# A change to a kernel

A Trainium2 kernel in Tile for eight cores. Each change is traced through the code before it is run; then its result is given, and at the end why.

## The inputs

From the reference program:

~~~python
kernel_name = 'mk_adaln_d1_jaxref_r4_3e44fa'
_drawn_inputs = setup_float32
def setup_float32(seed: int=0):
    np.random.seed(seed)
    _w = jnp.asarray
    def _L0_attn_setup():
        import jax, jax.numpy as jnp
        import numpy as np
        DIM = 256
        HEADS = 16
        HEAD_DIM = DIM // HEADS
        ROPE_BASE = 500000.0
        SCALE = HEAD_DIM ** (-0.5)
        def _rope_cos_sin(T, dtype=jnp.float32):
            inv_freq = 1.0 / ROPE_BASE ** (jnp.arange(0, HEAD_DIM, 2, dtype=jnp.float32) / HEAD_DIM)
            t = jnp.arange(T, dtype=jnp.float32)
            freqs = t[:, None] * inv_freq[None, :]
            emb = jnp.concatenate([freqs, freqs], axis=-1)
            return (jnp.cos(emb).astype(dtype), jnp.sin(emb).astype(dtype))
        def _rotate_half(x):
            x1, x2 = jnp.split(x, 2, axis=-1)
            return jnp.concatenate([-x2, x1], axis=-1)
        def _apply_rope(x, cos, sin):
            return x * cos + _rotate_half(x) * sin
        key = jax.random.key(0)
        k1, k2, k3 = jax.random.split(key, 3)
        B, T = (4, 1024)
        x = jax.random.normal(k1, (B, T, DIM), dtype=jnp.float32)
        W_qkv = jax.random.normal(k2, (DIM, 3 * DIM), dtype=jnp.float32) * DIM ** (-0.5)
        W_out = jax.random.normal(k3, (DIM, DIM), dtype=jnp.float32) * DIM ** (-0.5)
        return {'x': x, 'W_qkv': W_qkv, 'W_out': W_out}
    _L0_attn_in = _L0_attn_setup()
    def _L0_ffn_setup():
        import jax, jax.numpy as jnp
        import numpy as np
        E = 8
        K = 2
        CF = 1.25
        key = jax.random.key(0)
        kx, kr, kg, ku, kd = jax.random.split(key, 5)
        D, F = (256, 1024)
        x = jax.random.normal(kx, (4, 512, D), dtype=jnp.float32)
        router_w = 0.02 * jax.random.normal(kr, (E, D), dtype=jnp.float32)
        wg = jax.random.normal(kg, (E, D, F), dtype=jnp.float32) / np.sqrt(D)
        wu = jax.random.normal(ku, (E, D, F), dtype=jnp.float32) / np.sqrt(D)
        wd = jax.random.normal(kd, (E, F, D), dtype=jnp.float32) / np.sqrt(F)
        return {'x': x, 'router_w': router_w, 'wg': wg, 'wu': wu, 'wd': wd}
    _L0_ffn_in = _L0_ffn_setup()
    _L0_c = _w((lambda *s: np.random.randn(*s).astype(np.float32) * 0.05)(2, 256))
    _L0_wmod = _w((lambda *s: np.random.randn(*s).astype(np.float32) * 0.05)(256, 6 * 256) * 256 ** (-0.5))
    _d = {'L0_attn_x': _L0_attn_in['x'], 'L0_attn_W_qkv': _L0_attn_in['W_qkv'], 'L0_attn_W_out': _L0_attn_in['W_out'], 'L0_ffn_router_w': _L0_ffn_in['router_w'], 'L0_ffn_wg': _L0_ffn_in['wg'], 'L0_ffn_wu': _L0_ffn_in['wu'], 'L0_ffn_wd': _L0_ffn_in['wd'], 'L0_c': _L0_c, 'L0_wmod': _L0_wmod}
    _x0 = _d['L0_attn_x']
    _d['L0_attn_x'] = jax.random.normal(jax.random.fold_in(jax.random.key(0), 1), (2, 2048, 256), dtype=_x0.dtype)
    del _x0
    return _d
def setup_float32(seed=0):
    import zlib
    import numpy as np
    out = dict(_drawn_inputs(seed))
    spreads = {}
    factors = {'L0_attn_W_qkv': 7.195, 'L0_attn_W_out': 6.558}
    for name, (base, spread) in spreads.items():
        noise = np.random.default_rng([zlib.crc32(name.encode()), seed]).standard_normal(out[name].shape)
        drawn = base * np.exp(spread * noise) if base else spread * noise
        out[name] = jnp.asarray(drawn.astype(out[name].dtype))
    for name, factor in factors.items():
        out[name] = (out[name] * factor).astype(out[name].dtype)
    return out
def setup_inputs():
    return {k: jnp.asarray(v).astype(jnp.bfloat16) for k, v in setup_float32(0).items()}
~~~

## The kernel

This version passes the check below.

~~~python
import numpy as np
import ml_dtypes
import concourse.bass as bass
from concourse import mybir
from concourse.libnrt import CoreAddress, get_dma_mask_from_physical, logical_to_physical_core_id
BF = mybir.dt.bfloat16
F32 = mybir.dt.float32
U32 = mybir.dt.uint32
I32 = mybir.dt.int32
I16 = mybir.dt.int16
AF = mybir.ActivationFunctionType
ALU = mybir.AluOpType
AX = mybir.AxisListType
G8 = [list(range(8))]
CORES = ("core_a", "core_b", "hbm")
CAP = 640
NTH = 16
NPASS = 5
BIG = 1024.0
TILE_ORDER = "slots are in tile order: a later chunk has no row of an exchanged tile, or the repair runs"
INC0 = 3 * 16 + 4 * 8
def input_shard_spec():
    return {
        "L0_attn_x": ("core_a", ("core_b", "hbm"), None),
        "L0_c": ("core_a", None),
        "L0_ffn_wg": (CORES, None, None),
        "L0_ffn_wu": (CORES, None, None),
        "L0_ffn_wd": (CORES, None, None),
    }
def _const_bf():
    p = np.arange(128)
    ident = np.eye(128)
    upper = (p[:, None] < p[None, :]).astype(np.float64)
    ones = np.ones((128, 128))
    blk = (p[:, None] // 16 == p[None, :] // 16).astype(np.float64)
    iota = np.broadcast_to(p[None, :], (128, 128))
    return np.concatenate([ident, upper, ones, blk, iota], 1).astype(ml_dtypes.bfloat16)
def _const_f32():
    p = np.arange(128)
    ident = np.eye(128)
    prow = p[:, None].astype(np.float64)
    thr = np.broadcast_to(np.arange(1, NTH + 1)[None, :], (128, NTH))
    i8 = np.broadcast_to(np.arange(8)[None, :], (128, 8))
    i5 = np.broadcast_to(np.arange(5)[None, :], (128, 5))
    c1 = np.broadcast_to((np.arange(8)[None, :] * 4 + np.arange(4)[:, None] + 1).reshape(1, 32), (128, 32))
    neg = np.full((128, 4), -0.5)
    return np.concatenate([ident, prow, thr, i8, i5, c1, neg], 1).astype(np.float32)
def _const_core():
    inv = (1.0 / 500000.0 ** (np.arange(0, 16, 2, dtype=np.float32) / np.float32(16))).astype(np.float32)
    t = np.arange(2048, dtype=np.float32)
    fr = t[:, None] * inv[None, :]
    emb = np.concatenate([fr, fr], 1).astype(np.float32)
    cos, sin = np.cos(emb), np.sin(emb).copy()
    sin[:, :8] *= -1.0
    bf, f = [], []
    for r in range(8):
        b = (r % 4) * 512
        c, s = cos[b:b + 512], sin[b:b + 512]
        ctok = c.reshape(4, 128, 16).transpose(1, 0, 2).reshape(128, 64)
        stok = s.reshape(4, 128, 16).transpose(1, 0, 2).reshape(128, 64)
        cT = np.tile(c.T, (8, 1)) * 0.25
        sT = np.tile(s.T, (8, 1)) * 0.25
        bf.append(np.concatenate([ctok, stok, cT, sT], 1))
        f.append(np.broadcast_to((np.arange(8) // 4 == r // 4).astype(np.float32)[None], (128, 8)))
    return np.concatenate(bf, 0).astype(ml_dtypes.bfloat16), np.concatenate(f, 0).astype(np.float32)
def kernel(tc, ins, outs):
    nc = tc.nc
    V, S, P, T = nc.vector, nc.scalar, nc.gpsimd, nc.tensor
    out = outs[0]
    cbf_d = nc.inline_tensor(_const_bf(), "cbf")
    cf_d = nc.inline_tensor(_const_f32(), "cf32")
    kb, kf = _const_core()
    ccb_d = nc.inline_tensor(kb, "ccb")
    ccf_d = nc.inline_tensor(kf, "ccf")
    hall = nc.dram_tensor("hall", [4096, 256], BF)
    part = nc.dram_tensor("part", [4096, 256], BF)
    pool_cm = tc.sbuf_pool(name="sb", bufs=1)
    ps_cm = tc.psum_pool(name="ps", bufs=8)
    with pool_cm as sb, ps_cm as ps:
        def st(shape, dt, name, bufs=None):
            return sb.tile(shape, dt, name=name) if bufs is None else sb.tile(shape, dt, name=name, bufs=bufs)
        def bank(dt=F32, n=512):
            return ps.tile([128, n], dt, tag="bk", name="bk")
        x = st([128, 4, 256], BF, "x")
        nc.sync.dma_start(out=x[:], in_=ins["L0_attn_x"][0].rearrange("(t p) d -> p t d", p=128))
        cT = st([128, 2], BF, "cT")
        nc.scalar.dma_start(out=cT[:], in_=ins["L0_c"][0].rearrange("(k p) -> p k", p=128))
        S.preload_act_table_set("natural_log_exp_and_others")
        wmod = st([128, 2, 1536], BF, "wmod")
        wmod_v = ins["L0_wmod"].rearrange("(k p) n -> p k n", p=128)
        nc.sync.dma_start(out=wmod[:, :, 0:512], in_=wmod_v[:, :, 0:512])
        cbf = st([128, 640], BF, "cbf_s")
        nc.sync.dma_start(out=cbf[:], in_=cbf_d[:, :])
        wqkv = st([128, 2, 768], BF, "wqkv")
        wqkv_v = ins["L0_attn_W_qkv"].rearrange("(k p) n -> p k n", p=128)
        nc.sync.dma_start(out=wqkv[:, :, 256:768], in_=wqkv_v[:, :, 256:768])
        nc.sync.dma_start(out=wqkv[:, :, 0:256], in_=wqkv_v[:, :, 0:256])
        pid = nc.sync.partition_id()
        ccb = st([128, 1152], BF, "ccb_s")
        nc.sync.dma_start(out=ccb[:], in_=ccb_d[bass.ds(pid * 128, 128), :])
        ccf = st([128, 8], F32, "ccf_s")
        nc.sync.dma_start(out=ccf[:], in_=ccf_d[bass.ds(pid * 128, 128), :])
        cf = st([128, 194], F32, "cf_s")
        nc.sync.dma_start(out=cf[:], in_=cf_d[:, :])
        nc.sync.dma_start(out=wmod[:, :, 512:1536], in_=wmod_v[:, :, 512:1536])
        wo = st([128, 2, 256], BF, "wo")
        nc.sync.dma_start(out=wo[:], in_=ins["L0_attn_W_out"].rearrange("(k p) n -> p k n", p=128))
        rw = st([8, 256], BF, "rw")
        nc.sync.dma_start(out=rw[:], in_=ins["L0_ffn_router_w"][:, :])
        wg = st([128, 2, 1024], BF, "wg")
        nc.sync.dma_start(out=wg[:], in_=ins["L0_ffn_wg"][0].rearrange("(k p) n -> p k n", p=128))
        wu = st([128, 2, 1024], BF, "wu")
        nc.sync.dma_start(out=wu[:], in_=ins["L0_ffn_wu"][0].rearrange("(k p) n -> p k n", p=128))
        wd = st([128, 8, 256], BF, "wd")
        nc.sync.dma_start(out=wd[:], in_=ins["L0_ffn_wd"][0].rearrange("(k p) n -> p k n", p=128))
        ident, upper, ones, blk, iota = (cbf[:, i * 128:(i + 1) * 128] for i in range(5))
        identf = cf[:, 0:128]
        prow = cf[:, 128:129]
        thr_m = cf[:, 129:145]
        i8 = cf[:, 145:153]
        i5 = cf[:, 153:158]
        c1 = cf[:, 158:190]
        cosk = ccb[:, 0:64].rearrange("p (t d) -> p t d", t=4)
        sink = ccb[:, 64:128].rearrange("p (t d) -> p t d", t=4)
        cosq = ccb[:, 128:640]
        sinq = ccb[:, 640:1152]
        order = tc.manual_schedule(engines={mybir.EngineType.PE, mybir.EngineType.Activation, mybir.EngineType.DVE})
        order.__enter__()
        pidv = nc.vector.snap(nc.vector.partition_id() & 4)
        wz = st([128, 512], BF, "wz")
        V.memset(wz[:], 0.0)
        def warm(n, src=None):
            pw = bank()
            for _ in range(n):
                T.matmul(pw[:], wz[:, 0:128], wz[:] if src is None else src, start=True, stop=True)
        warm(10)
        epsb = st([128, 1], F32, "epsb")
        V.memset(epsb[:], 1e-5)
        tiny = st([128, 1], F32, "tiny")
        V.memset(tiny[:], 1e-37)
        th = st([128, 2], F32, "th")
        stt1 = st([128, 4, 6], F32, "stt1")
        mv1 = st([128, 4, 2], F32, "mv1")
        rs1 = st([128, 4], F32, "rs1")
        xn = st([128, 4, 256], BF, "xn")
        def stats1(t):
            V.bn_stats(stt1[:, t, :], x[:, t, :])
            V.bn_aggr(mv1[:, t, :], stt1[:, t, :])
        def rstd1(h):
            hs = slice(2 * h, 2 * h + 2)
            S.activation(rs1[:, hs], mv1[:, hs, 1], AF.Ln, bias=epsb[:])
            S.activation(rs1[:, hs], rs1[:, hs], AF.Exp, scale=-0.5)
        V.tensor_scalar(th[:], cT[:], -1.0, 80.0, op0=ALU.mult, op1=ALU.min)
        S.activation(th[:], th[:], AF.Exp)
        S.activation(th[:], th[:], AF.Ln, bias=1.0)
        S.activation(th[:], th[:], AF.Exp, scale=-1.0)
        stats1(0)
        stats1(1)
        rstd1(0)
        sil = st([128, 2], F32, "sil")
        hl = st([128, 2, 2], BF, "hl")
        V.tensor_tensor(sil[:], th[:], cT[:], op=ALU.mult)
        V.bn_stats(stt1[:, 2, :], x[:, 2, :])
        V.tensor_copy(hl[:, :, 0], sil[:])
        V.bn_aggr(mv1[:, 2, :], stt1[:, 2, :])
        V.tensor_tensor(hl[:, :, 1], sil[:], hl[:, :, 0], op=ALU.subtract)
        stats1(3)
        rstd1(1)
        srep = st([128, 4, 128], BF, "srep")
        P.tensor_copy(srep[:], hl[:].rearrange("p k h -> p (k h)").unsqueeze(2).to_broadcast([128, 4, 128]))
        def mod_T(mT, cols):
            for i, c in enumerate(cols):
                for k in range(2):
                    for h in range(2):
                        T.matmul(mT[:, i:i + 1], wmod[:, k, c:c + 128], hl[:, k, h:h + 1], start=(k + h == 0), stop=(k + h == 2))
        mT = bank()
        mod_T(mT, (0, 128, 256, 384))
        modc = st([128, 8], F32, "modc")
        for t in range(2):
            V.tensor_scalar(xn[:, t, :], x[:, t, :], mv1[:, t, 0:1], rs1[:, t:t + 1], op0=ALU.subtract, op1=ALU.mult)
        V.tensor_copy(modc[:, 0:2], mT[:, 0:2])
        V.tensor_scalar(modc[:, 2:4], mT[:, 2:4], 1.0, None, op0=ALU.add)
        for t in range(2, 4):
            V.tensor_scalar(xn[:, t, :], x[:, t, :], mv1[:, t, 0:1], rs1[:, t:t + 1], op0=ALU.subtract, op1=ALU.mult)
        hT = st([128, 2, 512], BF, "hT")
        for hf in range(2):
            pt = [bank(BF, 1024), bank(BF, 1024)]
            cs = slice(hf * 256, hf * 256 + 256)
            for k in range(2):
                for u in range(2):
                    T.transpose(pt[k][:, u * 128:(u + 1) * 128], xn[:, 2 * hf + u, k * 128:(k + 1) * 128], ident)
            V.tensor_scalar(hT[:, 0, cs], pt[0][:, 0:256], modc[:, 2:3], modc[:, 0:1], op0=ALU.mult, op1=ALU.add)
            S.activation(hT[:, 1, cs], pt[1][:, 0:256], AF.Identity, scale=modc[:, 3:4], bias=modc[:, 1:2])
        wqs = st([128, 2, 256], BF, "wqs")
        w3 = wqkv[:, :, 0:256].rearrange("p k (h d) -> p k h d", d=16)
        o3 = wqs[:].rearrange("p k (h d) -> p k h d", d=16)
        P.tensor_copy(o3[:, :, :, 0:8], w3[:, :, :, 8:16])
        P.tensor_copy(o3[:, :, :, 8:16], w3[:, :, :, 0:8])
        ksb = st([128, 4, 256], BF, "ksb")
        vsb = st([128, 4, 2, 132], BF, "vsb")
        P.memset(vsb[:, :, :, 128:129], 1.0)
        pks = []
        for t in range(4):
            pk = bank()
            for k in range(2):
                T.matmul(pk[:], hT[:, k, t * 128:(t + 1) * 128], wqkv[:, k, 256:768], start=(k == 0), stop=(k == 1))
            pks.append(pk)
        vv = [pk[:, 256:512].rearrange("p (g c) -> p g c", g=2) for pk in pks]
        S.copy(ksb[:, 0, :], pks[0][:, 0:256])
        V.tensor_copy(vsb[:, 0, :, 0:128], vv[0])
        S.copy(ksb[:, 1, :], pks[1][:, 0:256])
        S.copy(vsb[:, 1, :, 0:128], vv[1])
        for t in (2, 3):
            S.copy(ksb[:, t, :], pks[t][:, 0:256])
        for t in (2, 3):
            S.copy(vsb[:, t, :, 0:128], vv[t])
        qf = st([128, 2, 512], BF, "qf")
        qa = st([128, 2, 512], BF, "qa")
        qb = st([128, 2, 512], BF, "qb")
        qt = st([128, 2, 512], BF, "qt")
        pqs = []
        for g in range(2):
            pr = bank()
            for k in range(2):
                T.matmul(pr[:], wqs[:, k, g * 128:(g + 1) * 128], hT[:, k, :], start=(k == 0), stop=(k == 1))
            pq = bank()
            for k in range(2):
                T.matmul(pq[:], wqkv[:, k, g * 128:(g + 1) * 128], hT[:, k, :], start=(k == 0), stop=(k == 1))
            pqs.append((pq, pr))
        mT2 = bank()
        mod_T(mT2, (768, 896, 1024, 1152))
        pg = bank()
        for i, c in enumerate((512, 1280)):
            n = 0
            for k in range(2):
                for h in range(2):
                    T.matmul(pg[:, i * 256:(i + 1) * 256], srep[:, k * 2 + h, :], wmod[:, k, c:c + 256], start=(n == 0), stop=(n == 3))
                    n += 1
        kt1 = st([128, 4, 256], BF, "kt1")
        kt2 = st([128, 4, 256], BF, "kt2")
        kft = st([128, 4, 256], BF, "kft")
        def krope(u):
            us = slice(2 * u, 2 * u + 2)
            k4 = ksb[:, us, :].rearrange("p t (h d) -> p t h d", d=16)
            a4 = kt1[:, us, :].rearrange("p t (h d) -> p t h d", d=16)
            b4 = kt2[:, us, :].rearrange("p t (h d) -> p t h d", d=16)
            V.tensor_tensor(b4[:, :, :, 0:8], k4[:, :, :, 8:16], sink[:, us, 0:8].unsqueeze(2).to_broadcast([128, 2, 16, 8]), op=ALU.mult)
            V.tensor_tensor(b4[:, :, :, 8:16], k4[:, :, :, 0:8], sink[:, us, 8:16].unsqueeze(2).to_broadcast([128, 2, 16, 8]), op=ALU.mult)
            V.tensor_tensor(a4, k4, cosk[:, us, :].unsqueeze(2).to_broadcast([128, 2, 16, 16]), op=ALU.mult)
            V.tensor_tensor(kt1[:, us, :], kt1[:, us, :], kt2[:, us, :], op=ALU.add)
            V.tensor_scalar(kt2[:, us, :], kt1[:, us, :], 0.0, None, op0=ALU.min)
        def kexp(u):
            us = slice(2 * u, 2 * u + 2)
            S.activation(kt2[:, us, :], kt2[:, us, :], AF.Exp)
        def kmax(u):
            us = slice(2 * u, 2 * u + 2)
            V.tensor_scalar(kt1[:, us, :], kt1[:, us, :], 0.0, None, op0=ALU.max)
        def kfeat(u):
            us = slice(2 * u, 2 * u + 2)
            V.tensor_tensor(kft[:, us, :], kt1[:, us, :], kt2[:, us, :], op=ALU.add)
        krope(0)
        kexp(0)
        krope(1)
        S.copy(qb[:, 0, :], pqs[0][1][:])
        kexp(1)
        kmax(0)
        kmax(1)
        kfeat(0)
        kfeat(1)
        S.copy(qa[:, 0, :], pqs[0][0][:])
        S.copy(qb[:, 1, :], pqs[1][1][:])
        S.copy(qa[:, 1, :], pqs[1][0][:])
        V.tensor_tensor(qa[:, 0, :], qa[:, 0, :], cosq, op=ALU.mult)
        for g in range(2):
            P.tensor_tensor(qb[:, g, :], qb[:, g, :], sinq, op=ALU.mult)
        kvc = st([128, 2, 17], F32, "kvc")
        kvm = st([128, 2, 128], F32, "kvm")
        pvs = [bank(), bank()]
        for t in range(4):
            for g in range(2):
                T.matmul(pvs[g][:, 0:129], kft[:, t, g * 128:(g + 1) * 128], vsb[:, t, g, 0:129], start=(t == 0), stop=(t == 3))
        pm = bank()
        for i, c in enumerate((768, 1024)):
            for k in range(2):
                T.matmul(pm[:, i * 256:(i + 1) * 256], srep[:, k * 2, :], wmod[:, k, c:c + 256], start=(k == 0), stop=(k == 1))
        for g in range(2):
            V.tensor_tensor(kvm[:, g, :], pvs[g][:, 0:128], blk, op=ALU.mult)
            S.copy(kvc[:, g, 16:17], pvs[g][:, 128:129])
        V.tensor_reduce(kvc[:, :, 0:16], kvm[:].rearrange("p g (h v) -> p g v h", v=16), axis=AX.X, op=ALU.add)
        kvr = st([128, 8, 34], F32, "kvr")
        with tc.collective(replica_groups=G8, shared_outs=[kvr[:]], sems=1, stream="kv") as cc:
            inc = cc.remote_dma_broadcast_einops(kvr[:], kvc[:].rearrange("p g f -> p (g f)"), remote_sem=cc.sems[0], repeat="R p f -> S p R f")
            cc.wait_inc(cc.sems[0], inc, acquire=[kvr[:]])
        pgs = st([128, 512], F32, "pgs")
        gab = st([128, 512], F32, "gab")
        S.activation(pgs[:], pg[:], AF.Sign, bias=tiny[:])
        S.activation(gab[:], pg[:], AF.Abs)
        V.tensor_tensor(qa[:, 1, :], qa[:, 1, :], cosq, op=ALU.mult)
        for g in range(2):
            V.tensor_tensor(qa[:, g, :], qa[:, g, :], qb[:, g, :], op=ALU.add)
            V.tensor_scalar(qt[:, g, :], qa[:, g, :], 0.0, None, op0=ALU.min)
            S.activation(qt[:, g, :], qt[:, g, :], AF.Exp)
        V.scalar_tensor_tensor(gab[:, 0:256], gab[:, 0:256], 0.25, pgs[:, 0:256], op0=ALU.max, op1=ALU.mult)
        wog = st([128, 2, 256], BF, "wog")
        P.tensor_tensor(wog[:], wo[:], gab[:, 0:256].unsqueeze(1).to_broadcast([128, 2, 256]), op=ALU.mult)
        kvs = st([128, 2, 17], F32, "kvs")
        V.tensor_reduce(kvs[:].rearrange("p g f -> p (g f)"), kvr[:, bass.ds(pidv, 4), :].rearrange("p r f -> p f r"), axis=AX.X, op=ALU.add)
        warm(4, qt[:, 0, :])
        warm(2, qt[:, 1, :])
        for g in range(2):
            V.tensor_scalar(qa[:, g, :], qa[:, g, :], 0.0, None, op0=ALU.max)
        V.tensor_tensor(qf[:, 0, :], qa[:, 0, :], qt[:, 0, :], op=ALU.add)
        bdk = st([128, 2, 128], BF, "bdk")
        bds = st([128, 2, 8], BF, "bds")
        V.tensor_tensor(bds[:], kvs[:, :, 16:17].to_broadcast([128, 2, 8]), blk[:, 0:128:16].unsqueeze(1).to_broadcast([128, 2, 8]), op=ALU.mult)
        V.tensor_tensor(qf[:, 1, :], qa[:, 1, :], qt[:, 1, :], op=ALU.add)
        for g in range(2):
            V.tensor_tensor(bdk[:, g, :].rearrange("p (h v) -> p h v", v=16), kvs[:, g, 0:16].unsqueeze(1).to_broadcast([128, 8, 16]),
                            blk.rearrange("p (h v) -> p h v", v=16), op=ALU.mult)
        warm(2, qf[:, 0, :])
        S.copy(modc[:, 4:6], mT2[:, 0:2])
        S.activation(modc[:, 6:8], mT2[:, 2:4], AF.Identity, bias=1.0)
        rT = st([128, 2, 8], BF, "rT")
        rTs = st([128, 2, 8], BF, "rTs")
        pr_ = bank(BF, 1024)
        for k in range(2):
            T.transpose(pr_[:, k * 8:(k + 1) * 8], rw[:, k * 128:(k + 1) * 128], ident[0:8, 0:8])
        S.copy(rT[:], pr_[:, 0:16].rearrange("p (k e) -> p k e", k=2))
        for k in range(2):
            S.mul(rTs[:, k, :], pr_[:, k * 8:(k + 1) * 8], modc[:, 6 + k:7 + k])
        sbr = st([128, 2, 128], BF, "sbr")
        P.tensor_copy(sbr[:], modc[:, 4:6].unsqueeze(2).to_broadcast([128, 2, 128]))
        sbbc = st([128, 256], BF, "sbbc")
        cbbc = st([128, 256], BF, "cbbc")
        sbbc0 = st([128, 1], F32, "sbbc0")
        S.copy(sbbc[:], pm[:, 0:256])
        S.activation(cbbc[:], pm[:, 256:512], AF.Identity, bias=1.0)
        S.copy(sbbc0[:], pm[:, 0:1])
        P.tensor_scalar(gab[:, 256:512], gab[:, 256:512], 0.25, None, op0=ALU.max)
        P.tensor_tensor(gab[:, 256:512], gab[:, 256:512], pgs[:, 256:512], op=ALU.mult)
        zt = st([128, 8, 256], BF, "zt")
        P.memset(zt[:, 1:8, :], 0.0)
        P.memset(zt[:, 0, 8:256], 0.0)
        P.tensor_scalar(zt[:, 0, 0:8], kvr[:, :, 0], 0.0, None, op0=ALU.mult)
        part_z = part[:, :].rearrange("(j p a) d -> j p a d", p=128, a=8)
        for j in range(4):
            nc.sync.dma_start(out=part_z[j], in_=zt[:])
        pas = []
        def pa(t):
            return pas[t][:, 0:256]
        pd = bank()
        for t in range(4):
            for g in range(2):
                T.matmul(pd[:, t * 16 + g * 8:t * 16 + g * 8 + 8], qf[:, g, t * 128:(t + 1) * 128], bds[:, g, :], start=True, stop=True)
        pns = [bank(), bank()]
        def pn(t):
            return pns[t // 2][:, (t % 2) * 256:(t % 2) * 256 + 256]
        for t in range(4):
            for g in range(2):
                T.matmul(pn(t)[:, g * 128:(g + 1) * 128], qf[:, g, t * 128:(t + 1) * 128], bdk[:, g, :], start=True, stop=True)
        rden = st([128, 64], F32, "rden")
        V.tensor_scalar(rden[:], pd[:, 0:64], 1e-6, None, op0=ALU.max)
        V.reciprocal(rden[:], rden[:])
        warm(1)
        o_ = st([128, 4, 256], BF, "o_")
        oT = st([128, 4, 2, 128], BF, "oT")
        x1 = st([128, 4, 256], F32, "x1")
        stt2 = st([128, 4, 6], F32, "stt2")
        mv2 = st([128, 4, 2], F32, "mv2")
        rs2 = st([128, 4], F32, "rs2")
        h2n = st([128, 4, 256], BF, "h2n")
        h2b = st([128, 4, 256], BF, "h2b")
        h2T = st([128, 4, 2, 128], BF, "h2T")
        for t in range(4):
            V.tensor_tensor(o_[:, t, :].rearrange("p (h v) -> p h v", v=16), pn(t).rearrange("p (h v) -> p h v", v=16),
                            rden[:, t * 16:(t + 1) * 16].unsqueeze(2).to_broadcast([128, 16, 16]), op=ALU.mult)
        def oTr(t):
            pt = bank(BF, 1024)
            for g in range(2):
                T.transpose(pt[:, g * 128:(g + 1) * 128], o_[:, t, g * 128:(g + 1) * 128], ident)
            S.copy(oT[:, t].rearrange("p g c -> p (g c)"), pt[:, 0:256])
        def wout(t):
            pas.append(bank())
            T.matmul(pa(t), ident, x[:, t, :], start=True, stop=False)
            for g in range(2):
                T.matmul(pa(t), oT[:, t, g, :], wog[:, g, :], start=False, stop=(g == 1))
        oTr(0)
        oTr(1)
        wout(0)
        oTr(2)
        wout(1)
        oTr(3)
        wout(2)
        wout(3)
        pbr = bank()
        for k in range(2):
            T.matmul(pbr[:, 0:8], sbr[:, k, :], rT[:, k, :], start=(k == 0), stop=(k == 1))
        tie = st([128, 8], F32, "tie")
        brs = st([128, 8], F32, "brs")
        P.tensor_scalar(tie[:], i8, -1e-6, None, op0=ALU.mult)
        def stats2(t):
            V.bn_stats(stt2[:, t, :], pa(t))
            V.bn_aggr(mv2[:, t, :], stt2[:, t, :])
        def rstd2(h):
            hs = slice(2 * h, 2 * h + 2)
            S.activation(rs2[:, hs], mv2[:, hs, 1], AF.Ln, bias=epsb[:])
            S.activation(rs2[:, hs], rs2[:, hs], AF.Exp, scale=-0.5)
        def norm2(t):
            V.tensor_scalar(h2n[:, t, :], x1[:, t, :], mv2[:, t, 0:1], rs2[:, t:t + 1], op0=ALU.subtract, op1=ALU.mult)
        pl = bank()
        def router(t):
            pt = bank(BF, 1024)
            for k in range(2):
                T.transpose(pt[:, k * 128:(k + 1) * 128], h2n[:, t, k * 128:(k + 1) * 128], ident)
            return pt
        def logits(t):
            for k in range(2):
                T.matmul(pl[:, t * 8:(t + 1) * 8], h2T[:, t, k, :], rTs[:, k, :], start=(k == 0), stop=(k == 1))
        def hcopy(t, pt):
            S.copy(h2T[:, t].rearrange("p k c -> p (k c)"), pt[:, 0:256])
        stats2(0)
        S.copy(x1[:, 0, :], pa(0))
        stats2(1)
        S.copy(x1[:, 1, :], pa(1))
        rstd2(0)
        stats2(2)
        S.copy(x1[:, 2, :], pa(2))
        norm2(0)
        stats2(3)
        S.copy(x1[:, 3, :], pa(3))
        rstd2(1)
        norm2(1)
        S.copy(brs[:], pbr[:, 0:8])
        P.tensor_tensor(tie[:], tie[:], brs[:], op=ALU.add)
        pt0 = router(0)
        hcopy(0, pt0)
        pt1 = router(1)
        norm2(2)
        hcopy(1, pt1)
        pt2 = router(2)
        norm2(3)
        hcopy(2, pt2)
        logits(0)
        pt3 = router(3)
        logits(1)
        logits(2)
        V.tensor_copy(h2T[:, 3].rearrange("p k c -> p (k c)"), pt3[:, 0:256])
        logits(3)
        lg = st([128, 4, 8], F32, "lg")
        V.tensor_tensor(lg[:], pl[:, 0:32].rearrange("p (t e) -> p t e", t=4), tie[:].unsqueeze(1).to_broadcast([128, 4, 8]), op=ALU.add)
        mx = st([128, 4, 8], F32, "mx")
        for t in range(4):
            V.max(mx[:, t, :], lg[:, t, :])
        ex = st([128, 4, 8], F32, "ex")
        V.tensor_tensor(ex[:], lg[:], mx[:, :, 0:1].to_broadcast([128, 4, 8]), op=ALU.subtract)
        S.activation(ex[:], ex[:], AF.Exp)
        msk = st([128, 4, 8], F32, "msk")
        V.tensor_tensor(msk[:], lg[:], mx[:, :, 1:2].to_broadcast([128, 4, 8]), op=ALU.is_ge)
        V.tensor_tensor(msk[:], msk[:], ex[:], op=ALU.mult)
        den = st([128, 4], F32, "den")
        V.tensor_reduce(den[:], ex[:], axis=AX.X, op=ALU.add)
        p12 = st([128, 4], F32, "p12")
        V.tensor_reduce(p12[:], msk[:], axis=AX.X, op=ALU.add)
        V.scalar_tensor_tensor(den[:], den[:], 1e-6, p12[:], op0=ALU.mult, op1=ALU.add)
        V.reciprocal(den[:], den[:])
        wsel = st([128, 8, 4], F32, "wsel")
        V.tensor_tensor(wsel[:].rearrange("p e t -> p t e"), msk[:], den[:].unsqueeze(2).to_broadcast([128, 4, 8]), op=ALU.mult)
        w_r = st([128, 8, 4], F32, "w_r")
        with tc.collective(replica_groups=G8, shared_outs=[w_r[:]], sems=1, stream="w") as cc:
            inc = cc.remote_dma_broadcast_einops(w_r[:], wsel[:], remote_sem=cc.sems[0], rearrange="R p S f -> S p R f")
            cc.wait_inc(cc.sems[0], inc, acquire=[w_r[:]])
        order.__exit__(None, None, None)
        iotax = st([128, 128, 32], BF, "iotax")
        z0 = st([128, 1], F32, "z0")
        P.tensor_scalar(z0[:], w_r[:, 0, 0:1], 0.0, None, op0=ALU.mult)
        for cq in range(4):
            S.activation(iotax[:, :, cq * 8:cq * 8 + 8], iota.unsqueeze(2).to_broadcast([128, 128, 8]), AF.Identity, bias=z0[:])
        ev = st([128, 4, 8, 256], BF, "ev")
        i5x = st([128, 5, 32], BF, "i5x")
        P.tensor_copy(i5x[:], i5.unsqueeze(2).to_broadcast([128, 5, 32]))
        scn = st([128, 65], F32, "scn")
        zer = st([128, 64], F32, "zer")
        P.memset(zer[:], 0.0)
        P.memset(scn[:, 0:1], 0.0)
        P.tensor_tensor(h2b[:], h2n[:], cbbc[:].unsqueeze(1).to_broadcast([128, 4, 256]), op=ALU.mult)
        P.tensor_tensor(h2b[:, :, 1:256], h2b[:, :, 1:256], sbbc[:, 1:256].unsqueeze(1).to_broadcast([128, 4, 255]), op=ALU.add)
        sb0 = st([128, 1], F32, "sb0")
        P.tensor_scalar(sb0[:], w_r[:, 0, 0:1], 0.0, sbbc0[:], op0=ALU.mult, op1=ALU.add)
        P.tensor_scalar(h2b[:, :, 0], h2b[:, :, 0], sb0[:], None, op0=ALU.add)
        with tc.collective(replica_groups=G8, shared_outs=[hall[:, :]], sems=1, stream="h") as cc:
            inc = cc.remote_dma_broadcast_einops(hall[:, :], h2b[:], remote_sem=cc.sems[0], repeat="R p t d -> S (R t p) d")
            cc.wait_inc(cc.sems[0], inc, acquire=[hall[:, :]])
        wf = w_r[:].rearrange("p r t -> p (r t)")
        base = st([128, 4, 32], BF, "base")
        P.tensor_scalar(base[:, 0, :], prow.to_broadcast([128, 32]), -128.0, None, op0=ALU.add)
        P.tensor_copy(base[:, 1, :], c1)
        wt = w_r[:].rearrange("p r t -> p t r")
        b4 = base[:].rearrange("p a (t r) -> p a t r", t=4)
        V.tensor_copy(b4[:, 2], wt)
        V.tensor_tensor(b4[:, 3], wt, b4[:, 2], op=ALU.subtract)
        thr = st([128, NTH], F32, "thr", 2)
        lo = st([128, 1], F32, "lo", 2)
        V.memset(lo[:], 1e-30)
        step = 1.0 / NTH
        V.tensor_scalar(thr[:], thr_m, step, None, op0=ALU.mult)
        wb = wf.unsqueeze(2).to_broadcast([128, 32, NTH])
        for i in range(NPASS):
            cmp_ = st([128, 32, NTH], BF, "cmp", 2)
            pc = bank()
            for eng, j0, j1 in ((V, 0, 20), (V, 20, 32)):
                eng.tensor_tensor(cmp_[:, j0:j1, :], wb[:, j0:j1, :], thr[:].unsqueeze(1).to_broadcast([128, j1 - j0, NTH]), op=ALU.is_ge)
            for j in range(8):
                T.matmul(pc[:, 0:4 * NTH], ones, cmp_[:, 4 * j:4 * j + 4, :].rearrange("p a b -> p (a b)"), start=(j == 0), stop=(j == 7))
            last = i == NPASS - 1
            prep = st([128, NTH], F32, "prep", 2)
            if last:
                V.tensor_scalar(prep[:, 0:1], lo[:], step, None, op0=ALU.add)
            else:
                V.tensor_scalar(prep[:], thr_m, step / NTH, lo[:], op0=ALU.mult, op1=ALU.add)
            cnt = st([128, NTH], F32, "cnt", 2)
            V.tensor_reduce(cnt[:], pc[:, 0:4 * NTH].rearrange("p (a b) -> p b a", b=NTH), axis=AX.X, op=ALU.add)
            kj = st([128, NTH], F32, "kj", 2)
            kk = st([128, 1], F32, "kk", 2)
            V.tensor_scalar(kj[:], cnt[:], float(CAP) + 0.5, 0.0, op0=ALU.is_gt, op1=ALU.add, accum_out=kk[:])
            lo_n = st([128, 1], F32, "lo", 2)
            if last:
                hi_ = st([128, 1], F32, "hi_")
                V.scalar_tensor_tensor(hi_[:], kk[:], step, prep[:, 0:1], op0=ALU.mult, op1=ALU.add)
                V.scalar_tensor_tensor(lo_n[:], kk[:], step, lo[:], op0=ALU.mult, op1=ALU.add)
            else:
                thr = st([128, NTH], F32, "thr", 2)
                V.scalar_tensor_tensor(thr[:], kk[:].to_broadcast([128, NTH]), step, prep[:], op0=ALU.mult, op1=ALU.add)
                V.scalar_tensor_tensor(lo_n[:], kk[:], step, lo[:], op0=ALU.mult, op1=ALU.add)
                step /= NTH
            lo = lo_n
        gb16 = st([128, 2, 32], BF, "gb16")
        g4 = gb16[:].rearrange("p a (t r) -> p a t r", t=4)
        V.tensor_scalar(g4[:, 0], wt, hi_[:], None, op0=ALU.is_ge)
        V.scalar_tensor_tensor(g4[:, 1], wt, lo[:], g4[:, 0], op0=ALU.is_ge, op1=ALU.subtract)
        gflat = gb16[:].rearrange("p a c -> p (a c)")
        pp2 = bank()
        T.matmul(pp2[:, 0:64], ones, gflat, start=True, stop=True)
        pp = bank()
        T.matmul(pp[:, 0:64], upper, gflat, start=True, stop=True)
        V.tensor_tensor_scan(scn[:, 1:65], pp2[:, 0:64], zer[:], 0.0, op0=ALU.add, op1=ALU.add)
        ab = st([128, 2, 32], F32, "ab")
        V.scalar_tensor_tensor(ab[:].rearrange("p a c -> p (a c)"), scn[:, 0:64], -BIG, pp[:, 0:64], op0=ALU.add, op1=ALU.add)
        V.tensor_tensor(ab[:], ab[:], gb16[:], op=ALU.mult)
        order2 = tc.manual_schedule(engines={mybir.EngineType.PE, mybir.EngineType.DVE})
        order2.__enter__()
        posi = st([128, 3, 32], I16, "posi")
        V.scalar_tensor_tensor(posi[:, 0, :], ab[:, 0, :], BIG, ab[:, 1, :], op0=ALU.add, op1=ALU.add)
        V.tensor_scalar(posi[:, 2, :], posi[:, 0, :], 7, None, op0=ALU.logical_shift_right)
        V.tensor_scalar(posi[:, 1, :], posi[:, 0, :], 127, None, op0=ALU.bitwise_and)
        A = st([128, 128, 32], BF, "A")
        oh5 = st([128, 5, 32], BF, "oh5")
        pay = st([128, 4, 5, 32], BF, "pay")
        pi = bank()
        def build(eng, q):
            cs = slice(q * 8, q * 8 + 8)
            eng.tensor_tensor(A[:, :, cs], iotax[:, :, cs], posi[:, 1, cs].unsqueeze(1).to_broadcast([128, 128, 8]), op=ALU.is_equal)
        V.tensor_tensor(oh5[:], i5x[:], posi[:, 2, :].unsqueeze(1).to_broadcast([128, 5, 32]), op=ALU.is_equal)
        V.tensor_tensor(pay[:], oh5[:].unsqueeze(1).to_broadcast([128, 4, 5, 32]), base[:].unsqueeze(2).to_broadcast([128, 4, 5, 32]), op=ALU.mult)
        build(V, 0)
        build(V, 1)
        build(V, 2)
        build(V, 3)
        for c in range(32):
            T.matmul(pi[:, 0:20], A[:, :, c], pay[:, :, :, c].rearrange("p a b -> p (a b)"), start=(c == 0), stop=(c == 31))
        inv = st([128, 4, 5], F32, "inv")
        V.tensor_copy(inv[:, 0, :], pi[:, 0:5])
        idg = st([128, 5], I32, "idg")
        V.scalar_tensor_tensor(idg[:], pi[:, 5:10], 128.0, inv[:, 0, :], op0=ALU.mult, op1=ALU.add)
        V.tensor_copy(inv[:, 1:4, :], pi[:, 5:20].rearrange("p (a b) -> p a b", b=5))
        gidx = idg[:].bitcast(U32)
        wsl = st([128, 5], F32, "wsl")
        V.tensor_tensor(wsl[:], inv[:, 2, :], inv[:, 3, :], op=ALU.add)
        emp = st([128, 5], F32, "emp")
        V.tensor_scalar(emp[:], inv[:, 1, :], 0.5, 8192.0, op0=ALU.is_lt, op1=ALU.mult)
        ids = st([128, 5], I32, "ids")
        idf = st([128, 5], F32, "idf")
        V.scalar_tensor_tensor(idf[:], inv[:, 1, :], 128.0, inv[:, 0, :], op0=ALU.mult, op1=ALU.add)
        V.tensor_tensor(ids[:], idf[:], emp[:], op=ALU.add)
        sidx = ids[:].bitcast(U32)
        order2.__exit__(None, None, None)
        hg = [st([128, 256], BF, f"hg{c}") for c in range(5)]
        for c in range(5):
            P.indirect_dma_start(out=hg[c][:], out_offset=None, in_=hall[:, :],
                                 in_offset=bass.IndirectOffsetOnAxis(ap=gidx[:, c:c + 1], axis=0),
                                 bounds_check=4095, oob_is_err=False)
        hgT = st([128, 2, 640], BF, "hgT")
        act = st([128, 8, 640], BF, "act")
        yo = [st([128, 256], BF, f"yo{c}") for c in range(5)]
        acc = st([128, 4, 8, 256], BF, "acc")
        sg = [st([128, 256], F32, f"sg{i}") for i in range(4)]
        nsg = [0]
        scat = []
        early = []
        def load_T(c):
            pt = bank(BF, 1024)
            for k in range(2):
                T.transpose(pt[:, k * 128:(k + 1) * 128], hg[c][:, k * 128:(k + 1) * 128], ident)
            V.tensor_copy(hgT[:, :, c * 128:(c + 1) * 128], pt[:, 0:256].rearrange("p (k s) -> p k s", k=2))
        def gate_up(f, c0, c1_):
            a, b = c0 * 128, c1_ * 128
            p12_ = bank() if b - a <= 256 else None
            n = b - a
            for h, w in enumerate((wg, wu)):
                for k in range(2):
                    T.matmul(p12_[:, h * 256:h * 256 + n], w[:, k, f * 128:(f + 1) * 128], hgT[:, k, a:b], start=(k == 0), stop=(k == 1))
            s_ = sg[nsg[0] % 4]
            nsg[0] += 1
            S.activation(s_[:, 0:n], p12_[:, 0:n], AF.Silu)
            V.tensor_tensor(act[:, f, a:b], s_[:, 0:n], p12_[:, 256:256 + n], op=ALU.mult)
        def down(c):
            py = bank()
            for f in range(8):
                T.matmul(py[:, 0:256], act[:, f, c * 128:(c + 1) * 128], wd[:, f, :], start=(f == 0), stop=(f == 7))
            V.tensor_scalar(yo[c][:], py[:, 0:256], wsl[:, c:c + 1], None, op0=ALU.mult)
            si = P.indirect_dma_start(out=part[:, :], out_offset=bass.IndirectOffsetOnAxis(ap=sidx[:, c:c + 1], axis=0),
                                      in_=yo[c][:], in_offset=None, bounds_check=4095, oob_is_err=False)
            for o in scat:
                tc.declare_no_dep(si.ins, o.ins, reason="each expert slot holds a different token row")
            for o in early:
                tc.declare_no_dep(si.ins, o.ins, reason=TILE_ORDER)
            scat.append(si)
        ev_free = [acc[:], ev[:]]
        part_v = part[:, :].rearrange("(s t p) d -> s t p d", t=4, p=128)
        out_v = out.rearrange("b s d -> (b s) d").rearrange("(r t p) d -> t p r d", t=4, p=128)
        y = st([128, 4, 256], BF, "y")
        one = st([128, 1], F32, "one")
        between = st([128, 1], F32, "between")
        rgate = st([128, 256], F32, "rgate")
        x1g = st([128, 4, 256], F32, "x1g")
        with tc.collective(replica_groups=G8, shared_outs=ev_free, sems=10, stream="c") as cc:
            def exchange(t):
                inc = cc.remote_dma_broadcast_einops(acc[:, t], part_v[:, t], remote_sem=cc.sems[t], rearrange="R S p d -> S p R d", local_sem=cc.sems[9])
                cc.wait_inc(cc.sems[t], inc, acquire=[acc[:, t]])
                for o in scat[t + 2:]:
                    tc.declare_no_dep(cc.last_trigger.ins, o.ins, reason=TILE_ORDER)
                early.append(cc.last_trigger)
            pcs = {}
            def residual(t):
                pcs[t] = bank()
                T.matmul(pcs[t][:, 0:256], identf, x1g[:, t, :], start=True, stop=False)
            def combine(t):
                for r in range(8):
                    T.matmul(pcs[t][:, 0:256], ident, acc[:, t, r, :], start=False, stop=(r == 7))
                V.tensor_tensor(y[:, t, :], pcs[t][:, 0:256], gab[:, 256:512], op=ALU.mult)
            def peer(arm):
                rank = arm.logical % 8
                me = logical_to_physical_core_id(arm.logical, arm.node_id_4)
                root = logical_to_physical_core_id(arm.logical - rank, arm.node_id_4)
                return rank, CoreAddress.from_physical(root), get_dma_mask_from_physical(me, root)
            def send(t, rank, dst, mask):
                cc.remote_dma(ev[:, t, rank, :], y[:, t, :], remote_sem=cc.sems[4 + t], pid=dst.pnc, routing_id=dst.rid,
                              dma_engine_mask=mask, local_sem=cc.sems[8])
            def store(tiles, last):
                for arm in tc.SwitchCoreId([mybir.EngineType.Pool, mybir.EngineType.SP], n=128):
                    rank, dst, mask = peer(arm)
                    if rank == 0:
                        cc.wait_entry_barrier(synchronizes=[])
                        for t in tiles:
                            cc.wait_inc(cc.sems[4 + t], INC0, acquire=[ev[:, t, 1:8, :]])
                            nc.sync.dma_start(out=out_v[t, :, 0, :], in_=y[:, t, :])
                            nc.sync.dma_start(out=out_v[t, :, 1:8, :], in_=ev[:, t, 1:8, :])
                    else:
                        for t in tiles:
                            send(t, rank, dst, mask)
                        if last:
                            cc.wait_inc(cc.sems[8], 4 * bin(mask).count("1"), acquire_for_writing=[y[:]], block_collective=True)
            order3 = tc.manual_schedule(engines={mybir.EngineType.PE, mybir.EngineType.DVE, mybir.EngineType.Activation, mybir.EngineType.Pool})
            order3.__enter__()
            warm(8)
            load_T(0)
            warm(1)
            for f in range(8):
                gate_up(f, 0, 1)
                if f == 3:
                    load_T(1)
                if f == 5:
                    load_T(2)
                    V.tensor_scalar(one[:], hgT[:, 0, 0:1], 0.0, 1.0, op0=ALU.mult, op1=ALU.add)
                if f == 7:
                    V.tensor_scalar(rgate[:], gab[:, 256:512], one[:], None, op0=ALU.mult)
                    V.reciprocal(rgate[:], rgate[:])
                    P.tensor_tensor(x1g[:], x1[:], rgate[:].unsqueeze(1).to_broadcast([128, 4, 256]), op=ALU.mult)
            for f in range(8):
                gate_up(f, 1, 3)
                if f == 2:
                    load_T(3)
                if f == 4:
                    load_T(4)
            down(0)
            for f in range(8):
                gate_up(f, 3, 5)
                if f == 0:
                    down(1)
                    exchange(0)
                if f == 2:
                    down(2)
            exchange(1)
            down(3)
            down(4)
            residual(0)
            combine(0)
            P.memset(between[:], 0.0)
            exchange(2)
            store((0,), False)
            exchange(3)
            residual(1)
            warm(3)
            combine(1)
            residual(2)
            residual(3)
            warm(4)
            combine(2)
            combine(3)
            order3.__exit__(None, None, None)
            store((1, 2, 3), True)
            cc.wait_inc(cc.sems[9], 4 * nc.gpsimd.remote_dma_broadcast_local_sem_inc, acquire_for_writing=[part[:, :]], block_collective=True)
~~~

## The check

Each version is built for the chip and then run in the instruction-level simulator with its race detector on. The run must end, and the outputs must be finite and agree with the reference within bounds. A version can fail by a data race, a semaphore race, a deadlock, NaN or inf, wrong values, a read of memory that it has not written, or a refusal by the build. The simulator fills memory that was never written with NaN and refuses most reads of bytes that still belong to an earlier tile. Tile gives a tile its slot at its first write; tiles of one tag take their slots in the order in which the code first writes them, while other ready work may be reordered; a deadlock over slots is found when the kernel is built.

## Change 1, to the kernel above

~~~diff
--- before.py
+++ after.py
@@ -43,8 +43,8 @@
     i8 = np.broadcast_to(np.arange(8)[None, :], (128, 8))
     i5 = np.broadcast_to(np.arange(5)[None, :], (128, 5))
     c1 = np.broadcast_to((np.arange(8)[None, :] * 4 + np.arange(4)[:, None] + 1).reshape(1, 32), (128, 32))
-    neg = np.full((128, 4), -0.5)
-    return np.concatenate([ident, prow, thr, i8, i5, c1, neg], 1).astype(np.float32)
+    lim = np.broadcast_to(np.repeat([256, 384, 512, 4096], 8)[None, :], (128, 32))
+    return np.concatenate([ident, prow, thr, i8, i5, c1, lim], 1).astype(np.float32)
 def _const_core():
     inv = (1.0 / 500000.0 ** (np.arange(0, 16, 2, dtype=np.float32) / np.float32(16))).astype(np.float32)
     t = np.arange(2048, dtype=np.float32)
@@ -100,7 +100,7 @@
         nc.sync.dma_start(out=ccb[:], in_=ccb_d[bass.ds(pid * 128, 128), :])
         ccf = st([128, 8], F32, "ccf_s")
         nc.sync.dma_start(out=ccf[:], in_=ccf_d[bass.ds(pid * 128, 128), :])
-        cf = st([128, 194], F32, "cf_s")
+        cf = st([128, 222], F32, "cf_s")
         nc.sync.dma_start(out=cf[:], in_=cf_d[:, :])
         nc.sync.dma_start(out=wmod[:, :, 512:1536], in_=wmod_v[:, :, 512:1536])
         wo = st([128, 2, 256], BF, "wo")
@@ -120,6 +120,7 @@
         i8 = cf[:, 145:153]
         i5 = cf[:, 153:158]
         c1 = cf[:, 158:190]
+        lim = cf[:, 190:222]
         cosk = ccb[:, 0:64].rearrange("p (t d) -> p t d", t=4)
         sink = ccb[:, 64:128].rearrange("p (t d) -> p t d", t=4)
         cosq = ccb[:, 128:640]
@@ -582,6 +583,14 @@
         V.scalar_tensor_tensor(idf[:], inv[:, 1, :], 128.0, inv[:, 0, :], op0=ALU.mult, op1=ALU.add)
         V.tensor_tensor(ids[:], idf[:], emp[:], op=ALU.add)
         sidx = ids[:].bitcast(U32)
+        late = st([128, 2, 32], F32, "late")
+        late_n = st([128, 1], F32, "late_n")
+        late_r = st([128, 8], F32, "late_r")
+        late_s = st([128, 1], BF, "late_s")
+        flag = st([128, 1], I32, "flag")
+        V.tensor_tensor(late[:, 0, :], posi[:, 0, :], lim, op=ALU.is_ge)
+        V.scalar_tensor_tensor(late[:, 1, :], posi[:, 0, :], float(CAP), late[:, 0, :], op0=ALU.is_lt, op1=ALU.mult)
+        V.tensor_reduce(late_n[:], late[:, 1, :], axis=AX.X, op=ALU.add)
         order2.__exit__(None, None, None)
         hg = [st([128, 256], BF, f"hg{c}") for c in range(5)]
         for c in range(5):
@@ -632,7 +641,7 @@
         between = st([128, 1], F32, "between")
         rgate = st([128, 256], F32, "rgate")
         x1g = st([128, 4, 256], F32, "x1g")
-        with tc.collective(replica_groups=G8, shared_outs=ev_free, sems=10, stream="c") as cc:
+        with tc.collective(replica_groups=G8, shared_outs=ev_free + [late_r[:]], sems=11, stream="c") as cc:
             def exchange(t):
                 inc = cc.remote_dma_broadcast_einops(acc[:, t], part_v[:, t], remote_sem=cc.sems[t], rearrange="R S p d -> S p R d", local_sem=cc.sems[9])
                 cc.wait_inc(cc.sems[t], inc, acquire=[acc[:, t]])
@@ -671,6 +680,8 @@
                             cc.wait_inc(cc.sems[8], 4 * bin(mask).count("1"), acquire_for_writing=[y[:]], block_collective=True)
             order3 = tc.manual_schedule(engines={mybir.EngineType.PE, mybir.EngineType.DVE, mybir.EngineType.Activation, mybir.EngineType.Pool})
             order3.__enter__()
+            inc = cc.remote_dma_broadcast_einops(late_r[:].unsqueeze(2), late_n[:], remote_sem=cc.sems[10], repeat="R p f -> S p R f", local_sem=cc.sems[9])
+            cc.wait_inc(cc.sems[10], inc, acquire=[late_r[:]])
             warm(8)
             load_T(0)
             warm(1)
@@ -693,6 +704,13 @@
                     load_T(4)
             down(0)
             for f in range(8):
+                if f == 4:
+                    V.tensor_reduce(late_n[:], late_r[:], axis=AX.X, op=ALU.add)
+                    V.tensor_copy(late_s[:], late_n[:])
+                if f == 6:
+                    pl_ = bank()
+                    T.matmul(pl_[:, 0:1], ones, late_s[:], start=True, stop=True)
+                    V.tensor_copy(flag[:], pl_[:, 0:1])
                 gate_up(f, 3, 5)
                 if f == 0:
                     down(1)
@@ -718,4 +736,16 @@
             combine(3)
             order3.__exit__(None, None, None)
             store((1, 2, 3), True)
-            cc.wait_inc(cc.sems[9], 4 * nc.gpsimd.remote_dma_broadcast_local_sem_inc, acquire_for_writing=[part[:, :]], block_collective=True)
+            cc.wait_inc(cc.sems[9], 5 * nc.gpsimd.remote_dma_broadcast_local_sem_inc, acquire_for_writing=[part[:, :], late_n[:]], block_collective=True)
+        redo = nc.values_load(flag[0:1, 0:1], engines=[mybir.EngineType.Pool, mybir.EngineType.SP, mybir.EngineType.PE, mybir.EngineType.DVE], min_val=0, max_val=1 << 20)
+        with tc.If(redo > 0):
+            with tc.collective(replica_groups=G8, shared_outs=[acc[:], ev[:]], sems=6, stream="r") as cr:
+                for t in range(3):
+                    inc = cr.remote_dma_broadcast_einops(acc[:, t], part_v[:, t], remote_sem=cr.sems[t], rearrange="R S p d -> S p R d")
+                    cr.wait_inc(cr.sems[t], inc, acquire=[acc[:, t]])
+                for t in range(3):
+                    residual(t)
+                    combine(t)
+                    inc = cr.remote_dma_broadcast_einops(ev[:, t], y[:, t, :], remote_sem=cr.sems[3 + t], repeat="R p d -> S p R d")
+                    cr.wait_inc(cr.sems[3 + t], inc, acquire=[ev[:, t]])
+                    nc.sync.dma_start(out=out_v[t], in_=ev[:, t])
~~~

### Trace

1. The diff, in order.
   - `_const_f32`: four `neg` columns become 32 `lim` columns (256, 384, 512, 4096, eight of each).
   - `cf` grows to `[128, 222]`, and `lim = cf[:, 190:222]`.
   - After `sidx`: tiles `late`, `late_n`, `late_r`, `late_s`, `flag`, and three DVE instructions ending in `late_n`.
   - Collective "c": `late_r` joins the shared outputs; `sems` goes from 10 to 11.
   - Start of `order3`: `late_n` is broadcast into `late_r` on `sems[10]`, with local semaphore `sems[9]`.
   - In the `gate_up(f, 3, 5)` loop: at f=4 a reduction into `late_n` and a copy to `late_s`; at f=6 a matmul into a `bk` bank and a copy to `flag`.
   - The final wait counts 5 instead of 4 on `sems[9]` and acquires `late_n` too.
   - After the collective: `values_load` of `flag`, and a `tc.If` holding a second collective "r".

2. Constant width. 128 + 1 + 16 + 8 + 5 + 32 = 190, and with `lim` 222, equal to the new tile. The removed `neg` columns (190:194) have no reader in the kernel. Closed.

3. Does `lim` match the columns of `posi`? `posi` follows `g4`, `p a (t r)`, so column = t*8 + r, and `np.repeat(..., 8)` gives eight ranks to each tile. `exchange(0)` follows `down(0)` and `down(1)`: 256 slots. `exchange(1)` follows `down(2)`: 384. `exchange(2)` drops dependencies on `scat[4:]`: 512. `exchange(3)` drops none. An unselected token has `ab` = 0 in both halves, so `posi` = 1024; the `is_lt` 640 factor gives 0. The limits are right.

4. Operands. `late` is F32 from I16 and F32 inputs on VectorE, all in SBUF on partitions from 0. `late_n` is an F32 reduction, so no low-precision accumulation. `late_s` is BF and feeds a matmul against the BF `ones`; a nonzero count stays nonzero in bf16. The result is one column of one bank, copied by VectorE to I32. Each operand is legal for its engine.

5. Do all cores agree on `flag`? Each gets eight columns in `late_r`, sums them per partition, and the ones matmul sums over partitions. Every core holds the same total, so all take the same branch. A split collective is excluded.

6. PSUM slots. `pl_` takes one of eight `bk` banks at f=6, between the banks of `gate_up(5)` and `gate_up(6)`. Its reader follows at once on DVE. `late_s` was written at f=4 on the same ordered DVE stream. No bank is held across a wait on a later instruction.

7. Could the f=4 reduction deadlock? It needs `late_r` from eight cores. Each core triggers that broadcast at the head of `order3`, before any `gate_up`. The source needs only `posi` and `lim`. The entry barrier needs `acc`, `ev` and `late_r` free, and no earlier instruction uses them. No cycle appears.

8. Semaphore counts. `sems[10]` is index 10 of 11 and has one wait. `sems[9]` now receives the late broadcast plus `exchange(0..3)`: five increments of `remote_dma_broadcast_local_sem_inc`, and the only wait on it asks for five. One wait for the full total cannot be met by a partial set. No semaphore race here.

9. Who reads `late_n` and when is that reading over? The broadcast reads it:
   `inc = cc.remote_dma_broadcast_einops(late_r[:].unsqueeze(2), late_n[:], remote_sem=cc.sems[10], ..., local_sem=cc.sems[9])`.
   The end of the local read is signalled on `sems[9]`. The acquisition that allows a new write is `acquire_for_writing=[part[:, :], late_n[:]]`, the last line of the collective.

10. Yet at f=4 there stands `V.tensor_reduce(late_n[:], late_r[:], axis=AX.X, op=ALU.add)`. It writes `late_n` well before that line, at a point where two or three of the five local increments have been triggered at all. Question: does another line order this write after the broadcast's reads?

11. The reduction reads `late_r`, so it comes after `cc.wait_inc(cc.sems[10], inc, acquire=[late_r[:]])`. On core 0 that semaphore shows that eight sources have landed in core 0's own `late_r`, its self copy among them. It says nothing of core 0's copies going out to cores 1 to 7: those raise `sems[10]` on the receivers. Core 0 can therefore pass its wait while its copy to core 7 has still to read `late_n`.

12. Does elapsed time close it? About twenty `gate_up` rounds lie between, so the copies would normally have finished, but the race detector asks for an ordering edge. The Trainium skill's DMA page says that the ordering an author has is the completion semaphore, and that nothing orders DMAs across the 16 engines. A dependency on the trigger orders only the issue of the broadcast, not its reads. The completion semaphore here is `sems[9]`, and no wait on it precedes f=4.

13. Do the neighbours do the same? `part`, the other source on `sems[9]`, is written by later scatters, but those pairs carry a `declare_no_dep` with the row-disjoint reason `TILE_ORDER`. `late_n` is rewritten in the same 128 × 4 bytes, with no such disjointness. `kvc`, `wsel` and `h2b`, sources of earlier broadcasts, are never rewritten. `y` is sent under `sems[8]` and acquired before the repair writes it. So this is the one source rewritten before its acquisition.

14. The consequence in data: a peer that is read late would receive the core's global total instead of its own count. When all counts are 0 the bytes are 0 both times, so values would not show it; the unordered access remains.

15. The repair block. `flag` is written on DVE before `values_load`. `redo` is alike on all cores. The block reads `part` after the final wait, takes `acc` and `ev` through a fresh collective, and `x1g`, `ident` and `gab` persist. With expected slots of about 160 per token tile (640 over four), 160, 320 and 480 lie under 256, 384 and 512, so the branch is likely skipped. How the builder treats a collective inside `tc.If` is not shown.

16. Weighing. Shapes, counts, limits and bank use hold. The fault that the lines show is the DVE write of `late_n` at f=4 against this core's outgoing broadcast reads, released only by the later `sems[9]` wait. It does not depend on the data. The forecast is a data race on `late_n`; the residual doubt is whether the builder supplies its own ordering, or turns the early write into a refusal or a cycle.

Verdict before the run: it fails with a data race (chance of passing: 27 in 100).

### Result

The version failed with a data race.

~~~text
concourse.bass_interp.WorkerRaceCondition: Worker process crashed during simulation: 2 (exit code 1), 3 (exit code 1), 4 (exit code 1), 5 (exit code 1), 7 (exit code 1), 8 (exit code 1)
Worker 2 raised bass_rust.RaceCondition: Single-core race (core 1)
WRITE(late_n_778) without proper synchronization with prior op READ(late_n_778) that updates collective_1_88 to 32, but this WRITE only waited on collective_1_88 >= 16. The prior op reads the source of core 1's remote-DMA group 7: 7 of 8 directions arrived; core 1 semaphore 103: arrival value 24, this WRITE is ordered after 32; core 2 semaphore 103: arrival value 24, this WRITE is ordered after 16; core 3 semaphore 103: arrival value 24, this WRITE is ordered after 16; core 0 semaphore 103: arrival value 24, this WRITE is ordered after 16; core 7 semaphore 103: arrival value 24, this WRITE is  [cut]
Prior Instruction I-828 :  PL RemoteDMABroadcastHostgenTriggerAnt wait:S[monotonic_252]>=R[Pool_monotonic_252_cnt] out=[dt.float32@late_r_779_set:[[8, 128], [1, 8]]] in=[dt.float32@late_n_778_set:[[1, 128], [1, 1]]] contiguous_bytes=4 remote_sem=103 remote_sem_name=collective_2_88 local_sem_update=SyncUpdate(sync_type='semaphore', id=102, ant_name='collective_1_88', update_mode='sem-add-imm', update_value=16, update_reg=None) src_stride_d=0 src_stride_i=262144 src_stride_j=0 dst_stride_s=4 dst_stride_i=262144 dst_stride_j=0 dim_i=128 dim_j=1 dst_shared=False cce=0 cce_dtype=0 replica_group_siz [cut]
Current Instruction I-1046 : DVE TensorReduce wait:S[DMAHOSTGEN2_88]>=32 out=[dt.float32@late_n_778_set:[[1, 128], [1, 1]]] in=[dt.float32@late_r_779_set:[[8, 128], [1, 8]]] op=AluOpType.add axis=AxisListType.X  update:S[DVE_88]++1 layer=timed_kernel
Prior Instruction Traceback:
File "kernel.py", line 683, in kernel
inc = cc.remote_dma_broadcast_einops(late_r[:].unsqueeze(2), late_n[:], remote_sem=cc.sems[10], repe
~~~

## Why change 1 failed

Another version passed the same check. Against the failing version:

~~~diff
--- before.py
+++ after.py
@@ -586,6 +586,7 @@
         late = st([128, 2, 32], F32, "late")
         late_n = st([128, 1], F32, "late_n")
         late_r = st([128, 8], F32, "late_r")
+        late_t = st([128, 1], F32, "late_t")
         late_s = st([128, 1], BF, "late_s")
         flag = st([128, 1], I32, "flag")
         V.tensor_tensor(late[:, 0, :], posi[:, 0, :], lim, op=ALU.is_ge)
@@ -705,8 +706,8 @@
             down(0)
             for f in range(8):
                 if f == 4:
-                    V.tensor_reduce(late_n[:], late_r[:], axis=AX.X, op=ALU.add)
-                    V.tensor_copy(late_s[:], late_n[:])
+                    V.tensor_reduce(late_t[:], late_r[:], axis=AX.X, op=ALU.add)
+                    V.tensor_copy(late_s[:], late_t[:])
                 if f == 6:
                     pl_ = bank()
                     T.matmul(pl_[:, 0:1], ones, late_s[:], start=True, stop=True)
~~~

The broadcast I-828 takes `late_n[:]` as its source and `late_r[:].unsqueeze(2)` as its destination; with `repeat=` it is a push. Its own reads of `late_n` are finished when its local semaphore rises ("updates collective_1_88 to 32"). The kernel names that count for `late_n` only in the last line of the collective, `acquire_for_writing=[part[:, :], late_n[:]]`.

At f == 4, `V.tensor_reduce(late_n[:], late_r[:], ...)` (I-1046) already rewrites `late_n`. Its only link to the broadcast is `acquire=[late_r[:]]`, that is, arrivals in this core's `late_r`. Those show that the peers' pushes landed here, not that this core's push to all peers has read its source. The message says just this: ordered after collective_1_88 >= 16 where 32 is needed, and "7 of 8 directions arrived".

The rule comes from the message and from what `wait_inc` does, which is to make this core's later accesses of the acquired buffers wait for the count: the source of a push broadcast may be rewritten only after its own local count, or once the writer is ordered after the arrivals of all 8 directions that the message counts. The repair (hunks 1 and 2) reduces into `late_t`, which no DMA reads, so `late_n` is never rewritten. That cures it.

A chip could be harmed: the DMA page gives no order without the completion semaphore, so a peer could receive a partition's eight-core sum in place of this core's count. When every count is 0 the bytes agree; the actual counts are not printed.

The trace in hindsight. The forecast was right, for the right cause; steps 9 to 11 decided it, and the message confirms 12's need of an ordering edge.

Two side statements need mending. Step 10 is loose: "two or three of the five local increments have been triggered"; before f=4 come the late broadcast and `exchange(0)` (f=0), so two; `exchange(1)` follows the loop. Step 14: "the core's global total" is false; at f=4 the reduction writes one sum over the eight cores for each partition, and only the `ones` matmul at f=6 adds the partitions.

Step 15's doubt about the `tc.If` is settled for the build by the passing version; whether its run entered the branch is not shown.

To carry over. When an added instruction rewrites the source of a push broadcast, check that it waits for that broadcast's local count; an acquire on the received buffer orders arrivals here, not this core's outgoing reads.
